# A change to a kernel

A Trainium2 kernel in Tile for eight cores. Each change is traced through the code before it is run; then its result is given, and at the end why.

## The inputs

From the reference program:

~~~python
kernel_name = 'mk_conv_attn_hybrid_d2_conv_nchw512_r4_565495'
~~~

The reference program's inputs, by name, type and shape, before any split over the cores:

~~~text
x: bfloat16 [8, 128, 16, 16]
L0_conv_wq: bfloat16 [64, 128]
L0_conv_bq: bfloat16 [64]
L0_conv_wk: bfloat16 [64, 128]
L0_conv_bk: bfloat16 [64]
L0_conv_wv: bfloat16 [128, 128]
L0_conv_wkm: bfloat16 [1, 128]
L0_conv_bkm: bfloat16 [1]
L0_conv_gamma: bfloat16 [1]
L1_attn_q_w: bfloat16 [128, 128]
L1_attn_q_b: bfloat16 [128]
L1_attn_k_w: bfloat16 [128, 128]
L1_attn_k_b: bfloat16 [128]
L1_attn_v_w: bfloat16 [128, 128]
L1_attn_v_b: bfloat16 [128]
L1_attn_out_w: bfloat16 [128, 128]
L1_attn_out_b: bfloat16 [128]
L1_ffn_router_w: bfloat16 [128, 8]
L1_ffn_w1: bfloat16 [8, 128, 256]
L1_ffn_w2: bfloat16 [8, 256, 128]
L1_ffn_w3: bfloat16 [8, 128, 256]
~~~

## The kernel

This version passes the check below. Lines that stand in the diff are not repeated here, as marked.

~~~python
import math
from concourse import bass, mybir
from concourse.libnrt import (
    PhysicalAddress,
    get_dma_mask_from_physical,
    logical_to_physical_core_id,
)
BF = mybir.dt.bfloat16
F32 = mybir.dt.float32
ALU = mybir.AluOpType
ACT = mybir.ActivationFunctionType
AX = mybir.AxisListType
def input_shard_spec():
    return {}
def kernel(tc, ins, outs):
# ... lines 16 to 45 stand in the diff
            ab[n] = load(nc.gpsimd, f"{n}_b", [128, 1], ins[f"L1_attn_{n}_b"].rearrange("(p o) -> p o", o=1))
        ob = load(nc.gpsimd, "out_b", [1, 128], ins["L1_attn_out_b"].rearrange("(o p) -> o p", o=1))
        rw = load(nc.gpsimd, "rw", [128, 8], ins["L1_ffn_router_w"][:, :])
# ... lines 49 to 287 stand in the diff
~~~

## The check

Each version is built for the chip and then run in the instruction-level simulator with its race detector on. The run must end, and the outputs must be finite and agree with the reference within bounds. A version can fail by a data race, a semaphore race, a deadlock, NaN or inf, wrong values, a read of memory that it has not written, or a refusal by the build. The simulator fills memory that was never written with NaN and refuses most reads of bytes that still belong to an earlier tile. Tile gives a tile its slot at its first write; tiles of one tag take their slots in the order in which the code first writes them, while other ready work may be reordered; a deadlock over slots is found when the kernel is built.

## Change 1, to the kernel above

~~~diff
--- before.py
+++ after.py
@@ -16,30 +16,39 @@
     nc = tc.nc
     out = outs[0]
     x = ins["x"].rearrange("b c h w -> c b (h w)")
-    pid = nc.vector.partition_id()
     with (
         tc.tile_pool(name="const", bufs=1) as cp,
         tc.tile_pool(name="work", bufs=1) as wp,
-        tc.tile_pool(name="psum", bufs=8, space=bass.MemoryType.PSUM) as pp,
+        tc.tile_pool(name="psc", bufs=4, space=bass.MemoryType.PSUM) as pc,
+        tc.tile_pool(name="psm", bufs=3, space=bass.MemoryType.PSUM) as pm,
+        tc.tile_pool(name="psy", bufs=1, space=bass.MemoryType.PSUM) as py,
     ):
-        def bank(dt=F32):
-            n = 512 if dt == F32 else 1024
-            return pp.tile([128, n], dt, tag="ps", name="ps")
+        def cbank(dt=F32):
+            return pc.tile([128, 512 if dt == F32 else 1024], dt, tag="c", name="c")
+        def mbank():
+            return pm.tile([128, 512], F32, tag="m", name="m")
+        def wt(shape, dt, name):
+            return wp.tile(shape, dt, name=name)
         def load(eng, name, shape, src, dt=BF):
             t = cp.tile(shape, dt, name=name)
             eng.dma_start(out=t[:], in_=src)
             return t
+        pid = nc.vector.partition_id()
+        nc.scalar.preload_act_table_set("natural_log_exp_and_others")
+        xh = [cp.tile([128, 4, 256], BF, name=f"xh{i}") for i in range(2)]
         wq = load(nc.sync, "wq", [64, 128], ins["L0_conv_wq"][:, :])
-        xall = cp.tile([128, 8, 256], BF, name="xall")
-        nc.scalar.dma_start(out=xall[:, 0:4, :], in_=x[:, 0:4, :])
-        nc.sync.dma_start(out=xall[:, 4:8, :], in_=x[:, 4:8, :])
-        wk = load(nc.gpsimd, "wk", [64, 128], ins["L0_conv_wk"][:, :])
+        wk = load(nc.scalar, "wk", [64, 128], ins["L0_conv_wk"][:, :])
+        nc.gpsimd.dma_start(out=xh[0][:], in_=x[:, 0:4, :])
+        nc.sync.dma_start(out=xh[1][:], in_=x[:, 4:8, :])
+        bq = load(nc.scalar, "bq", [64, 1], ins["L0_conv_bq"].rearrange("(p o) -> p o", o=1))
+        wkm = load(nc.scalar, "wkm", [128, 1], ins["L0_conv_wkm"].rearrange("o c -> c o"))
         wv = load(nc.sync, "wv", [128, 128], ins["L0_conv_wv"][:, :])
-        bq = load(nc.gpsimd, "bq", [64, 1], ins["L0_conv_bq"].rearrange("(p o) -> p o", o=1))
-        wkm = load(nc.gpsimd, "wkm", [128, 1], ins["L0_conv_wkm"].rearrange("o c -> c o"))
-        gam = load(nc.gpsimd, "gam", [128, 1], ins["L0_conv_gamma"][:].partition_broadcast(128))
-        aw = {}
-        ab = {}
+        gam = load(nc.sync, "gam", [128, 1], ins["L0_conv_gamma"][:].partition_broadcast(128))
+        ident = cp.tile([128, 128], BF, name="ident")
+        nc.vector.memset(ident[:], 1.0)
+        nc.gpsimd.affine_select(out=ident[:], in_=ident[:], compare_op=ALU.is_equal, fill=0.0,
+                                base=0, pattern=[[-1, 128]], channel_multiplier=1)
+        aw, ab = {}, {}
         for n in ("q", "k", "v", "out"):
             aw[n] = load(nc.sync, f"{n}_w", [128, 128], ins[f"L1_attn_{n}_w"][:, :])
         for n in ("q", "k", "v"):
@@ -49,239 +58,305 @@
         w1 = load(nc.sync, "w1", [128, 8, 256], ins["L1_ffn_w1"].rearrange("e d f -> d e f"))
         w3 = load(nc.sync, "w3", [128, 8, 256], ins["L1_ffn_w3"].rearrange("e d f -> d e f"))
         w2 = load(nc.sync, "w2", [128, 8, 2, 128], ins["L1_ffn_w2"].rearrange("e (p j) d -> p e j d", j=2))
-        ident = cp.tile([128, 128], BF, name="ident")
-        nc.gpsimd.memset(ident[:], 1.0)
-        nc.gpsimd.affine_select(out=ident[:], in_=ident[:], compare_op=ALU.is_equal, fill=0.0,
-                                base=0, pattern=[[-1, 128]], channel_multiplier=1)
-        identh = cp.tile([128, 128], BF, name="identh")
-        nc.vector.tensor_scalar_mul(identh[:], ident[:], 0.5)
-        identf = cp.tile([128, 128], F32, name="identf")
-        nc.vector.tensor_copy(identf[:], ident[:])
-        blk = cp.tile([128, 128], BF, name="blk")
-        nc.gpsimd.memset(blk[:], 1.0)
-        nc.gpsimd.affine_select(out=blk[:].rearrange("p (h d) -> p h d", d=16), in_=blk[:].rearrange("p (h d) -> p h d", d=16),
-                                compare_op=ALU.is_ge, fill=0.0, base=0, pattern=[[-16, 8], [0, 16]], channel_multiplier=1)
-        nc.gpsimd.affine_select(out=blk[:].rearrange("p (h d) -> p h d", d=16), in_=blk[:].rearrange("p (h d) -> p h d", d=16),
-                                compare_op=ALU.is_ge, fill=0.0, base=15, pattern=[[16, 8], [0, 16]], channel_multiplier=-1)
-        wd = cp.tile([128, 8, 128], BF, name="wd")
-        for d in range(8):
-            nc.gpsimd.tensor_scalar(wd[:, d, :], blk[:], math.cos(math.pi / 16 * d), 1.0, ALU.mult, ALU.mult)
-        ones = cp.tile([1, 128], BF, name="ones")
-        nc.vector.memset(ones[:], 1.0)
-        eps5 = cp.tile([128, 1], F32, name="eps5")
-        nc.vector.memset(eps5[:], 1e-5)
-        every = cp.tile([128, 8, 256], BF, name="every")
-        nc.gpsimd.memset(every[:], 0.0)
-        mt_ps = bank()
-        nc.tensor.matmul(mt_ps[:, 0:128], lhsT=wq[:], rhs=wk[:], start=True, stop=True)
-        nc.tensor.matmul(mt_ps[:, 128:129], lhsT=wk[:], rhs=bq[:], start=True, stop=True)
-        mt = cp.tile([128, 128], BF, name="mt")
-        nc.vector.tensor_scalar_mul(mt[:], mt_ps[:, 0:128], 0.125)
-        u = cp.tile([128, 1], F32, name="u")
-        nc.vector.scalar_tensor_tensor(u[:], mt_ps[:, 128:129], 0.125, wkm[:], ALU.mult, ALU.add)
-        wt_ps = bank(BF)
-        gamf = cp.tile([128, 1], F32, name="gamf")
-        nc.vector.tensor_copy(gamf[:], gam[:])
-        nc.tensor.transpose(wt_ps[:, 0:128], wv[:], ident[:])
-        wvT = cp.tile([128, 128], BF, name="wvT")
-        nc.vector.tensor_scalar_mul(wvT[:], wt_ps[:, 0:128], gamf[:])
-        wt2_ps = bank(BF)
-        awT = cp.tile([128, 4, 128], BF, name="awT")
-        for i, n in enumerate(("q", "k", "v", "out")):
-            nc.tensor.transpose(wt2_ps[:, i * 128:(i + 1) * 128], aw[n][:], ident[:])
-        nc.scalar.copy(awT[:].rearrange("p a b -> p (a b)"), wt2_ps[:, 0:512])
-        abf = cp.tile([128, 3], F32, name="abf")
-        for i, n in enumerate(("q", "k", "v")):
-            nc.vector.tensor_copy(abf[:, i:i + 1], ab[n][:])
-        xown = wp.tile([128, 8, 32], BF, name="xown")
-        nc.vector.tensor_copy(xown[:, 0:4, :], xall[:, 0:4, bass.ds(pid * 32, 32)])
-        nc.vector.tensor_copy(xown[:, 4:8, :], xall[:, 4:8, bass.ds(pid * 32, 32)])
-        xo = xown[:].rearrange("p b m -> p (b m)")
-        g_ps = bank()
-        nc.tensor.matmul(g_ps[:, 0:256], lhsT=mt[:], rhs=xo, start=True, stop=True)
-        g = wp.tile([128, 256], BF, name="g")
-        nc.vector.tensor_scalar_add(g[:], g_ps[:, 0:256], u[:])
-        sim = bank()
-        for b in range(8):
-            g2, j = divmod(b, 4)
-            nc.tensor.matmul(sim[32 * j:32 * j + 32, g2 * 256:(g2 + 1) * 256],
-                             lhsT=g[:, b * 32:(b + 1) * 32], rhs=xall[:, b, :], start=True, stop=True)
-        nmax = wp.tile([128, 2], F32, name="nmax")
-        nc.vector.tensor_reduce(nmax[:], sim[:].rearrange("p (g n) -> p g n", g=2), axis=AX.X, op=ALU.max, negate=True)
-        P = wp.tile([128, 2, 256], BF, name="P")
-        ssum = wp.tile([128, 2], F32, name="ssum")
-        for g2 in range(2):
-            nc.scalar.activation(P[:, g2, :], sim[:, g2 * 256:(g2 + 1) * 256], ACT.Exp, bias=nmax[:, g2:g2 + 1],
-                                 accum_out=ssum[:, g2:g2 + 1])
-        rs = wp.tile([128, 2], F32, name="rs")
-        nc.vector.reciprocal(rs[:], ssum[:])
-        vT = wp.tile([128, 8, 2, 128], BF, name="vT")
-        for q4 in range(4):
-            v_ps = bank()
-            for i in range(4):
-                b, h = divmod(q4 * 4 + i, 2)
-                nc.tensor.matmul(v_ps[:, i * 128:(i + 1) * 128], lhsT=xall[:, b, h * 128:(h + 1) * 128],
-                                 rhs=wvT[:], start=True, stop=True)
-            dst = vT[:, 2 * q4:2 * q4 + 2, :, :].rearrange("p a h o -> p (a h o)")
-            if q4 % 2:
-                nc.vector.tensor_copy(dst, v_ps[:])
-            else:
-                nc.scalar.copy(dst, v_ps[:])
-        xT_ps = bank(BF)
-        for g2 in range(2):
-            nc.tensor.transpose(xT_ps[:, g2 * 128:(g2 + 1) * 128], xo[:, g2 * 128:(g2 + 1) * 128], ident[:])
-        xT = wp.tile([128, 2, 128], BF, name="xT")
-        nc.vector.tensor_copy(xT[:].rearrange("p a b -> p (a b)"), xT_ps[:, 0:256])
-        PT = wp.tile([128, 4, 128], BF, name="PT")
-        pt_ps = bank(BF)
-        for i in range(4):
-            g2, h = divmod(i, 2)
-            nc.tensor.transpose(pt_ps[:, i * 128:(i + 1) * 128], P[:, g2, h * 128:(h + 1) * 128], ident[:])
-        nc.vector.tensor_copy(PT[:, 0:2, :].rearrange("p a b -> p (a b)"), pt_ps[:, 0:256])
-        nc.vector.tensor_copy(PT[:, 2:4, :].rearrange("p a b -> p (a b)"), pt_ps[:, 256:512])
-        x1 = wp.tile([128, 2, 128], F32, name="x1")
-        for g2 in range(2):
-            av = bank()
-            for j in range(4):
-                b = 4 * g2 + j
-                for h in range(2):
-                    nc.tensor.matmul(av[32 * j:32 * j + 32, 0:128], lhsT=PT[:, 2 * g2 + h, 32 * j:32 * j + 32],
-                                     rhs=vT[:, b, h, :], start=(h == 0), stop=(h == 1))
-            nc.vector.scalar_tensor_tensor(x1[:, g2, :], av[:, 0:128], rs[:, g2:g2 + 1], xT[:, g2, :], ALU.mult, ALU.add)
-        def layernorm(src, tag):
-            st = wp.tile([128, 2, 6], F32, name=f"st{tag}")
-            mv = wp.tile([128, 2, 2], F32, name=f"mv{tag}")
-            for g2 in range(2):
-                nc.vector.bn_stats(st[:, g2, :], src[:, g2, :])
-                nc.vector.bn_aggr(mv[:, g2, :], st[:, g2, :])
-            ln = wp.tile([128, 2], F32, name=f"ln{tag}")
-            rstd = wp.tile([128, 2], F32, name=f"rstd{tag}")
-            nc.scalar.activation(ln[:], mv[:, :, 1], ACT.Ln, bias=eps5[:])
-            nc.scalar.activation(rstd[:], ln[:], ACT.Exp, scale=-0.5)
-            xn = wp.tile([128, 2, 128], BF, name=f"xn{tag}")
-            for g2 in range(2):
-                nc.vector.tensor_scalar(xn[:, g2, :], src[:, g2, :], mv[:, g2, 0:1], rstd[:, g2:g2 + 1],
-                                        ALU.subtract, ALU.mult)
-            t_ps = bank(BF)
-            for g2 in range(2):
-                nc.tensor.transpose(t_ps[:, g2 * 128:(g2 + 1) * 128], xn[:, g2, :], ident[:])
-            xnT = wp.tile([128, 256], BF, name=f"xnT{tag}")
-            nc.vector.tensor_copy(xnT[:], t_ps[:, 0:256])
-            return xnT
-        lnT = layernorm(x1, "a")
-        qkv = {}
-        for i, n in enumerate(("k", "q", "v")):
-            wi = ("q", "k", "v").index(n)
-            ps = bank()
-            nc.tensor.matmul(ps[:, 0:256], lhsT=awT[:, wi, :], rhs=lnT[:], start=True, stop=True)
-            t = wp.tile([128, 256], BF, name=f"t_{n}")
-            if n == "q":
-                nc.vector.tensor_scalar(t[:], ps[:, 0:256], abf[:, wi:wi + 1], 0.0, ALU.add, ALU.max)
-            elif n == "k":
-                nc.scalar.activation(t[:], ps[:, 0:256], ACT.Relu, bias=abf[:, wi:wi + 1])
-            else:
-                nc.scalar.activation(t[:], ps[:, 0:256], ACT.Identity, bias=abf[:, wi:wi + 1])
-            qkv[n] = t
-        offs = [0, 256, 512, 704, 864, 1024, 1120, 1184]
-        prod = wp.tile([128, 1280], BF, name="prod")
-        den = bank()
-        num = bank()
-        T = wp.tile([128, 1280], BF, name="T")
-        sb = [bank(), bank(), bank()]
-        for d in range(8):
-            L = 256 - 32 * d
-            o = offs[d]
-            nc.vector.tensor_tensor(prod[:, o:o + L], qkv["q"][:, 32 * d:], qkv["k"][:, 0:L], ALU.mult)
-        for d in range(8):
-            L = 256 - 32 * d
-            o = offs[d]
-            bk, so = divmod(o, 512)
-            nc.tensor.matmul(sb[bk][:, so:so + L], lhsT=wd[:, d, :], rhs=prod[:, o:o + L], start=True, stop=True)
-            nc.tensor.matmul(den[:, 32 * d:256], lhsT=wd[:, d, :], rhs=prod[:, o:o + L], start=(d == 0), stop=(d == 7))
-            nc.vector.tensor_tensor(T[:, o:o + L], sb[bk][:, so:so + L], qkv["v"][:, 0:L], ALU.mult)
-        for d in range(8):
-            L = 256 - 32 * d
-            o = offs[d]
-            nc.tensor.matmul(num[:, 32 * d:256], lhsT=ident[:], rhs=T[:, o:o + L], start=(d == 0), stop=(d == 7))
-        denc = wp.tile([128, 256], F32, name="denc")
-        nc.vector.tensor_scalar_max(denc[:], den[:, 0:256], 1e-6)
-        rden = wp.tile([128, 256], F32, name="rden")
-        nc.vector.reciprocal(rden[:], denc[:])
-        att = wp.tile([128, 256], BF, name="att")
-        nc.vector.tensor_tensor(att[:], num[:, 0:256], rden[:], ALU.mult)
-        ao = bank()
-        for g2 in range(2):
-            nc.tensor.matmul(ao[:, g2 * 128:(g2 + 1) * 128], lhsT=att[:, g2 * 128:(g2 + 1) * 128], rhs=awT[:, 3, :],
-                             start=True, stop=False)
-            nc.tensor.matmul(ao[:, g2 * 128:(g2 + 1) * 128], lhsT=ones[:], rhs=ob[:], start=False, stop=True)
-        x2 = wp.tile([128, 2, 128], F32, name="x2")
-        nc.vector.tensor_tensor(x2[:].rearrange("p a b -> p (a b)"), ao[:, 0:256], x1[:].rearrange("p a b -> p (a b)"), ALU.add)
-        x2T = layernorm(x2, "b")
-        lg = bank()
-        for g2 in range(2):
-            nc.tensor.matmul(lg[:, g2 * 8:(g2 + 1) * 8], lhsT=x2T[:, g2 * 128:(g2 + 1) * 128], rhs=rw[:], start=True, stop=True)
-        m8 = wp.tile([128, 2, 8], F32, name="m8")
-        nb = wp.tile([128, 2], F32, name="nb")
-        th = wp.tile([128, 2, 8], F32, name="th")
-        mk = wp.tile([128, 2, 8], F32, name="mk")
-        for g2 in range(2):
-            nc.vector.max(m8[:, g2, :], lg[:, g2 * 8:(g2 + 1) * 8])
-        nc.vector.tensor_scalar(nb[:], m8[:, :, 0], -0.5, None, ALU.mult)
-        nc.vector.scalar_tensor_tensor(nb[:], m8[:, :, 1], -0.5, nb[:], ALU.mult, ALU.add)
-        for g2 in range(2):
-            nc.scalar.activation(th[:, g2, :], lg[:, g2 * 8:(g2 + 1) * 8], ACT.Tanh, bias=nb[:, g2:g2 + 1])
-            nc.vector.tensor_scalar(mk[:, g2, :], lg[:, g2 * 8:(g2 + 1) * 8], m8[:, g2, 1:2], None, ALU.is_ge)
-        cmb = wp.tile([128, 2, 8], BF, name="cmb")
-        nc.vector.scalar_tensor_tensor(cmb[:].rearrange("p a b -> p (a b)"), th[:].rearrange("p a b -> p (a b)"), 1.0,
-                                       mk[:].rearrange("p a b -> p (a b)"), ALU.add, ALU.mult)
-        x2s = wp.tile([128, 8, 256], BF, name="x2s")
-        for ep in range(4):
-            cb = bank()
-            for i in range(2):
-                for g2 in range(2):
-                    e = ep * 2 + i
-                    nc.tensor.matmul(cb[:, i * 256 + g2 * 128:i * 256 + (g2 + 1) * 128],
-                                     lhsT=cmb[:, g2, e:e + 1].to_broadcast([128, 128]), rhs=identh[:], start=True, stop=True)
-            for i in range(2):
-                nc.vector.tensor_tensor(x2s[:, ep * 2 + i, :], cb[:, i * 256:(i + 1) * 256], x2T[:], ALU.mult)
-        y = bank()
-        sg = wp.tile([128, 8, 512], BF, name="sg")
-        h = wp.tile([128, 8, 2, 256], BF, name="h")
-        for e in range(8):
-            gp = bank()
-            for j in range(2):
-                nc.tensor.matmul(gp[:, j * 256:(j + 1) * 256], lhsT=w1[:, e, j::2], rhs=x2T[:], start=True, stop=True)
-            nc.scalar.activation(sg[:, e, :], gp[:], ACT.Silu)
-            up = bank()
-            for j in range(2):
-                nc.tensor.matmul(up[:, j * 256:(j + 1) * 256], lhsT=w3[:, e, j::2], rhs=x2s[:, e, :], start=True, stop=True)
-            nc.vector.tensor_tensor(h[:, e, :, :].rearrange("p a b -> p (a b)"), up[:], sg[:, e, :], ALU.mult)
-            for j in range(2):
-                nc.tensor.matmul(y[:, 0:256], lhsT=w2[:, e, j, :], rhs=h[:, e, j, :],
-                                 start=(e == 0 and j == 0), stop=(e == 7 and j == 1))
-            if e == 0:
-                for g2 in range(2):
-                    nc.tensor.matmul(y[:, g2 * 128:(g2 + 1) * 128], lhsT=x2[:, g2, :], rhs=identf[:], start=False, stop=False)
-        nc.vector.tensor_copy(every[:, 0, :], y[:, 0:256])
-        fin = wp.tile([128, 8, 256], BF, name="fin")
-        with tc.collective(replica_groups=[list(range(8))], shared_outs=[every[:]], sems=1) as cc:
-            (recv,) = cc.sems
-            for arm in tc.SwitchCoreId([mybir.EngineType.Pool]):
-                rank = arm.logical % 8
-                base = arm.logical - rank
-                def phys(r):
-                    return logical_to_physical_core_id(base + r, arm.node_id_4)
-                if rank == 0:
-                    cc.wait_entry_barrier(synchronizes=[every[:]])
-                    n = sum(bin(get_dma_mask_from_physical(phys(r), phys(0))).count("1") for r in range(1, 8))
-                    cc.wait_inc(recv, n, acquire=[every[:]])
+        every = [cp.tile([128, 8, 128], BF, name=f"every{i}") for i in range(2)]
+        for i in range(2):
+            nc.vector.memset(every[i][:], 0.0)
+        with tc.collective(replica_groups=[list(range(8))], shared_outs=[every[0][:], every[1][:]], sems=2) as cc:
+            blk = cp.tile([128, 128], BF, name="blk")
+            nc.vector.memset(blk[:], 1.0)
+            b3 = blk[:].rearrange("p (h d) -> p h d", d=16)
+            nc.gpsimd.affine_select(out=b3, in_=b3, compare_op=ALU.is_ge, fill=0.0, base=0,
+                                    pattern=[[-16, 8], [0, 16]], channel_multiplier=1)
+            nc.gpsimd.affine_select(out=b3, in_=b3, compare_op=ALU.is_ge, fill=0.0, base=15,
+                                    pattern=[[16, 8], [0, 16]], channel_multiplier=-1)
+            wd = cp.tile([128, 8, 128], BF, name="wd")
+            for d in range(8):
+                nc.gpsimd.tensor_scalar(wd[:, d, :], blk[:], math.cos(math.pi / 16 * d), 1.0, ALU.mult, ALU.mult)
+            identh = cp.tile([128, 128], BF, name="identh")
+            nc.gpsimd.tensor_scalar(identh[:], ident[:], 0.5, 1.0, ALU.mult, ALU.mult)
+            identf = cp.tile([128, 128], F32, name="identf")
+            nc.gpsimd.tensor_copy(identf[:], ident[:])
+            ones = cp.tile([1, 128], BF, name="ones")
+            nc.vector.memset(ones[:], 1.0)
+            eps5 = cp.tile([128, 1], F32, name="eps5")
+            nc.vector.memset(eps5[:], 1e-5)
+            mhalf = cp.tile([128, 1], F32, name="mhalf")
+            nc.vector.memset(mhalf[:], -0.5)
+            kpad = cp.tile([128, 352], BF, name="kpad")
+            vpad = cp.tile([128, 352], BF, name="vpad")
+            nc.vector.memset(kpad[:, 0:96], 0.0)
+            nc.vector.memset(vpad[:, 0:96], 0.0)
+            mt_ps = cbank()
+            nc.tensor.matmul(mt_ps[:, 0:128], lhsT=wq[:], rhs=wk[:], start=True, stop=True)
+            nc.tensor.matmul(mt_ps[:, 128:129], lhsT=wk[:], rhs=bq[:], start=True, stop=True)
+            mt = cp.tile([128, 128], BF, name="mt")
+            nc.vector.tensor_scalar_mul(mt[:], mt_ps[:, 0:128], 0.125)
+            u = cp.tile([128, 1], F32, name="u")
+            nc.vector.scalar_tensor_tensor(u[:], mt_ps[:, 128:129], 0.125, wkm[:], ALU.mult, ALU.add)
+            gamf = cp.tile([128, 1], F32, name="gamf")
+            nc.vector.tensor_copy(gamf[:], gam[:])
+            wvT = cp.tile([128, 128], BF, name="wvT")
+            awT = cp.tile([128, 4, 128], BF, name="awT")
+            abf = cp.tile([128, 3], F32, name="abf")
+            rwf = cp.tile([128, 8], F32, name="rwf")
+            def prep_wv():
+                ps = cbank(BF)
+                nc.tensor.transpose(ps[:, 0:128], wv[:], ident[:])
+                nc.vector.tensor_scalar_mul(wvT[:], ps[:, 0:128], gamf[:])
+            def prep_attn():
+                ps = cbank(BF)
+                for i, n in enumerate(("q", "k", "v", "out")):
+                    nc.tensor.transpose(ps[:, i * 128:(i + 1) * 128], aw[n][:], ident[:])
+                nc.scalar.copy(awT[:].rearrange("p a b -> p (a b)"), ps[:, 0:512])
+                for i, n in enumerate(("q", "k", "v")):
+                    nc.gpsimd.tensor_copy(abf[:, i:i + 1], ab[n][:])
+                nc.gpsimd.tensor_copy(rwf[:], rw[:])
+            def rstd_act(var, tag):
+                ln = wt([128, 1], F32, f"ln{tag}")
+                r = wt([128, 1], F32, f"rstd{tag}")
+                nc.scalar.activation(ln[:], var, ACT.Ln, bias=eps5[:])
+                nc.scalar.activation(r[:], ln[:], ACT.Exp, scale=-0.5)
+                return r
+            def rstd_pool(var, tag):
+                ve = wt([128, 1], F32, f"ve{tag}")
+                r = wt([128, 1], F32, f"rstd{tag}")
+                nc.vector.tensor_scalar_add(ve[:], var, 1e-5)
+                nc.gpsimd.tensor_tensor(r[:], ve[:], mhalf[:], ALU.pow)
+                return r
+            def stats(src, tag):
+                st = wt([128, 6], F32, f"st{tag}")
+                mv = wt([128, 2], F32, f"mv{tag}")
+                nc.vector.bn_stats(st[:], src)
+                nc.vector.bn_aggr(mv[:], st[:])
+                return mv
+            X1, X2, X2T, CMB = {}, {}, {}, {}
+            def l0(h):
+                xs = xh[h]
+                xo = wt([128, 4, 32], BF, f"xo{h}")
+                nc.vector.tensor_copy(xo[:], xs[:, :, bass.ds(pid * 32, 32)])
+                xof = xo[:].rearrange("p b m -> p (b m)")
+                g_ps = cbank()
+                nc.tensor.matmul(g_ps[:, 0:128], lhsT=mt[:], rhs=xof, start=True, stop=True)
+                g = wt([128, 128], BF, f"g{h}")
+                nc.vector.tensor_scalar_add(g[:], g_ps[:, 0:128], u[:])
+                sim = cbank()
+                for j in range(4):
+                    nc.tensor.matmul(sim[32 * j:32 * j + 32, 0:256], lhsT=g[:, j * 32:(j + 1) * 32], rhs=xs[:, j, :],
+                                     start=True, stop=True)
+                nmax = wt([128, 1], F32, f"nmax{h}")
+                nc.vector.tensor_reduce(nmax[:], sim[:, 0:256], axis=AX.X, op=ALU.max, negate=True)
+                P = wt([128, 256], BF, f"P{h}")
+                ssum = wt([128, 1], F32, f"ssum{h}")
+                nc.scalar.activation(P[:], sim[:, 0:256], ACT.Exp, bias=nmax[:], accum_out=ssum[:])
+                rs = wt([128, 1], F32, f"rs{h}")
+                nc.vector.reciprocal(rs[:], ssum[:])
+                if h == 0:
+                    prep_wv()
+                vT = wt([128, 4, 2, 128], BF, f"vT{h}")
+                for p in range(2):
+                    v_ps = cbank()
+                    for i in range(4):
+                        j, hh = divmod(p * 4 + i, 2)
+                        nc.tensor.matmul(v_ps[:, i * 128:(i + 1) * 128], lhsT=xs[:, j, hh * 128:(hh + 1) * 128],
+                                         rhs=wvT[:], start=True, stop=True)
+                    dst = vT[:, 2 * p:2 * p + 2, :, :].rearrange("p a h o -> p (a h o)")
+                    if p:
+                        nc.vector.tensor_copy(dst, v_ps[:])
+                    else:
+                        nc.scalar.copy(dst, v_ps[:])
+                xT_ps = cbank(BF)
+                nc.tensor.transpose(xT_ps[:, 0:128], xof, ident[:])
+                xT = wt([128, 128], BF, f"xT{h}")
+                nc.scalar.copy(xT[:], xT_ps[:, 0:128])
+                pt_ps = cbank(BF)
+                for i in range(2):
+                    nc.tensor.transpose(pt_ps[:, i * 128:(i + 1) * 128], P[:, i * 128:(i + 1) * 128], ident[:])
+                PT = wt([128, 2, 128], BF, f"PT{h}")
+                nc.vector.tensor_copy(PT[:].rearrange("p a b -> p (a b)"), pt_ps[:, 0:256])
+                av = cbank()
+                for j in range(4):
+                    for i in range(2):
+                        nc.tensor.matmul(av[32 * j:32 * j + 32, 0:128], lhsT=PT[:, i, 32 * j:32 * j + 32],
+                                         rhs=vT[:, j, i, :], start=(i == 0), stop=(i == 1))
+                x1 = wt([128, 128], F32, f"x1{h}")
+                nc.vector.scalar_tensor_tensor(x1[:], av[:, 0:128], rs[:], xT[:], ALU.mult, ALU.add)
+                X1[h] = x1
+            def attn(h):
+                x1 = X1[h]
+                mv = stats(x1[:], f"a{h}")
+                r = rstd_act(mv[:, 1:2], f"a{h}")
+                xn = wt([128, 128], BF, f"xn{h}")
+                nc.vector.tensor_scalar(xn[:], x1[:], mv[:, 0:1], r[:], ALU.subtract, ALU.mult)
+                t_ps = cbank(BF)
+                nc.tensor.transpose(t_ps[:, 0:128], xn[:], ident[:])
+                lT = wt([128, 128], BF, f"lT{h}")
+                nc.vector.tensor_copy(lT[:], t_ps[:, 0:128])
+                if h == 0:
+                    prep_attn()
+                o = 96 + 128 * h
+                q = wt([128, 128], BF, f"q{h}")
+                ps = cbank()
+                for i in range(3):
+                    nc.tensor.matmul(ps[:, i * 128:(i + 1) * 128], lhsT=awT[:, i, :], rhs=lT[:], start=True, stop=True)
+                nc.vector.tensor_scalar(q[:], ps[:, 0:128], abf[:, 0:1], 0.0, ALU.add, ALU.max)
+                nc.scalar.activation(kpad[:, o:o + 128], ps[:, 128:256], ACT.Relu, bias=abf[:, 1:2])
+                nc.scalar.activation(vpad[:, o:o + 128], ps[:, 256:384], ACT.Identity, bias=abf[:, 2:3])
+                nd = 4 if h == 0 else 8
+                def win(t, r0, n):
+                    a = t[:, 32 * r0:32 * r0 + 128]
+                    return bass.AP(a.tensor, a.offset, [a.ap[0], [32, n], [1, 128]])
+                prod = wt([128, nd, 128], BF, f"prod{h}")
+                T = wt([128, nd, 128], BF, f"T{h}")
+                qb = q[:].unsqueeze(1).to_broadcast([128, 4, 128])
+                for r0 in range(0, nd, 4):
+                    nc.vector.tensor_tensor(prod[:, r0:r0 + 4, :], qb, win(kpad, r0, 4), ALU.mult)
+                small = cbank()
+                for r in range(nd):
+                    d = nd - 1 - r
+                    nc.tensor.matmul(small[:, 0:8], lhsT=prod[:, r, :], rhs=wd[:, d, ::16], start=(r == 0), stop=(r == nd - 1))
+                rd = wt([128, 8], F32, f"rd{h}")
+                nc.vector.reciprocal(rd[:], small[:, 0:8])
+                nc.vector.tensor_scalar_min(rd[:], rd[:], 1e6)
+                rb_ps = cbank()
+                nc.tensor.matmul(rb_ps[:, 0:128], lhsT=rd[:].unsqueeze(2).to_broadcast([128, 8, 16]), rhs=identf[:],
+                                 start=True, stop=True)
+                rb = wt([128, 128], F32, f"rb{h}")
+                nc.scalar.copy(rb[:], rb_ps[:, 0:128])
+                for r0 in range(0, nd, 4):
+                    s_ps = cbank()
+                    for i in range(4):
+                        nc.tensor.matmul(s_ps[:, i * 128:(i + 1) * 128], lhsT=wd[:, nd - 1 - r0 - i, :], rhs=prod[:, r0 + i, :],
+                                         start=True, stop=True)
+                    nc.vector.tensor_tensor(T[:, r0:r0 + 4, :], s_ps[:].rearrange("p (a b) -> p a b", b=128), win(vpad, r0, 4),
+                                            ALU.mult)
+                num = cbank()
+                for r in range(nd):
+                    nc.tensor.matmul(num[:, 0:128], lhsT=ident[:], rhs=T[:, r, :], start=(r == 0), stop=(r == nd - 1))
+                att = wt([128, 128], BF, f"att{h}")
+                nc.vector.tensor_tensor(att[:], num[:, 0:128], rb[:], ALU.mult)
+                ao = cbank()
+                nc.tensor.matmul(ao[:, 0:128], lhsT=ones[:], rhs=ob[:], start=True, stop=False)
+                nc.tensor.matmul(ao[:, 0:128], lhsT=att[:], rhs=awT[:, 3, :], start=False, stop=True)
+                x2 = wt([128, 128], F32, f"x2{h}")
+                nc.vector.tensor_tensor(x2[:], ao[:, 0:128], x1[:], ALU.add)
+                X2[h] = x2
+            def router(h):
+                x2 = X2[h]
+                mv = stats(x2[:], f"b{h}")
+                r = rstd_act(mv[:, 1:2], f"b{h}") if h == 0 else rstd_pool(mv[:, 1:2], f"b{h}")
+                xn = wt([128, 128], F32, f"yn{h}")
+                nc.vector.tensor_scalar(xn[:], x2[:], mv[:, 0:1], r[:], ALU.subtract, ALU.mult)
+                t_ps = cbank()
+                nc.tensor.transpose(t_ps[:, 0:128], xn[:], identf[:])
+                x2T = wt([128, 128], BF, f"x2T{h}")
+                nc.vector.tensor_copy(x2T[:], t_ps[:, 0:128])
+                x2Tf = wt([128, 128], F32, f"x2Tf{h}")
+                nc.vector.tensor_copy(x2Tf[:], t_ps[:, 0:128])
+                X2T[h] = x2T
+                lg = cbank()
+                nc.tensor.matmul(lg[:, 0:8], lhsT=x2Tf[:], rhs=rwf[:], start=True, stop=True)
+                m8 = wt([128, 8], F32, f"m8{h}")
+                nc.vector.max(m8[:], lg[:, 0:8])
+                nb = wt([128, 1], F32, f"nb{h}")
+                nc.vector.tensor_scalar(nb[:], m8[:, 0:1], m8[:, 1:2], -0.5, ALU.add, ALU.mult)
+                th = wt([128, 8], F32, f"th{h}")
+                nc.scalar.activation(th[:], lg[:, 0:8], ACT.Tanh, bias=nb[:])
+                mk = wt([128, 8], F32, f"mk{h}")
+                nc.vector.tensor_scalar(mk[:], lg[:, 0:8], m8[:, 1:2], None, ALU.is_ge)
+                cmb = wt([128, 8], BF, f"cmb{h}")
+                nc.vector.scalar_tensor_tensor(cmb[:], th[:], 1.0, mk[:], ALU.add, ALU.mult)
+                CMB[h] = cmb
+            Y, XS, MINE = {}, {}, {}
+            def combine(h, half):
+                if half == 0:
+                    XS[h] = wt([128, 8, 128], BF, f"xs{h}")
+                cb = mbank()
+                for i in range(4):
+                    e = half * 4 + i
+                    nc.tensor.matmul(cb[:, i * 128:(i + 1) * 128], lhsT=CMB[h][:, e:e + 1].to_broadcast([128, 128]),
+                                     rhs=identh[:], start=True, stop=True)
+                x2b = X2T[h][:].unsqueeze(1).to_broadcast([128, 4, 128])
+                dst = XS[h][:, half * 4:half * 4 + 4, :]
+                if half == 0:
+                    nc.vector.tensor_tensor(dst, cb[:].rearrange("p (a b) -> p a b", b=128), x2b, ALU.mult)
                 else:
-                    pa = PhysicalAddress.from_phys(phys(0), node_id=arm.node_id_4)
-                    cc.remote_dma(every[:, rank, :], every[:, 0, :], remote_sem=recv, pid=pa.pnc, routing_id=pa.rid,
-                                  dma_engine_mask=get_dma_mask_from_physical(arm.pa.phys, pa.phys))
-        ev = every[:].rearrange("p r (b m) -> p b r m", b=8)
-        nc.vector.tensor_copy(fin[:, 0:4, :].rearrange("p b (r m) -> p b r m", r=8), ev[:, 0:4])
-        nc.vector.tensor_copy(fin[:, 4:8, :].rearrange("p b (r m) -> p b r m", r=8), ev[:, 4:8])
-        o = out.rearrange("b c h w -> c b (h w)")
-        nc.sync.dma_start(out=o[:, 0:4, :], in_=fin[:, 0:4, :])
-        nc.scalar.dma_start(out=o[:, 4:8, :], in_=fin[:, 4:8, :])
+                    cs = wt([128, 4, 128], BF, f"cs{h}")
+                    nc.scalar.copy(cs[:].rearrange("p a b -> p (a b)"), cb[:])
+                    nc.gpsimd.tensor_tensor(dst, cs[:], x2b, ALU.mult)
+            def moe_pair(h, p):
+                if p == 0:
+                    Y[h] = py.tile([128, 512], F32, tag="y", name="y")
+                y = Y[h]
+                gp = mbank()
+                for i in range(2):
+                    for j in range(2):
+                        nc.tensor.matmul(gp[:, (2 * i + j) * 128:(2 * i + j + 1) * 128], lhsT=w1[:, 2 * p + i, j::2],
+                                         rhs=X2T[h][:], start=True, stop=True)
+                sg = wt([128, 512], BF, f"sg{h}{p}")
+                nc.scalar.activation(sg[:], gp[:], ACT.Silu)
+                if p in (0, 1):
+                    combine(h, p)
+                up = mbank()
+                for i in range(2):
+                    for j in range(2):
+                        nc.tensor.matmul(up[:, (2 * i + j) * 128:(2 * i + j + 1) * 128], lhsT=w3[:, 2 * p + i, j::2],
+                                         rhs=XS[h][:, 2 * p + i, :], start=True, stop=True)
+                hb = wt([128, 512], BF, f"hb{h}{p}")
+                nc.vector.tensor_tensor(hb[:], up[:], sg[:], ALU.mult)
+                if p == 0:
+                    nc.tensor.matmul(y[:, 0:128], lhsT=X2[h][:], rhs=identf[:], start=True, stop=False)
+                for i in range(2):
+                    for j in range(2):
+                        nc.tensor.matmul(y[:, 0:128], lhsT=w2[:, 2 * p + i, j, :],
+                                         rhs=hb[:, (2 * i + j) * 128:(2 * i + j + 1) * 128],
+                                         start=False, stop=(p == 3 and i == 1 and j == 1))
+            def finish(h):
+                MINE[h] = wt([128, 128], BF, f"mine{h}")
+                nc.vector.tensor_copy(MINE[h][:], Y[h][:, 0:128])
+            def gather(h):
+                recv = cc.sems[h]
+                for arm in tc.SwitchCoreId([mybir.EngineType.Pool]):
+                    rank = arm.logical % 8
+                    base = arm.logical - rank
+                    def phys(r):
+                        return logical_to_physical_core_id(base + r, arm.node_id_4)
+                    if rank == 0:
+                        cc.wait_entry_barrier(synchronizes=[every[h][:]])
+                        n = sum(bin(get_dma_mask_from_physical(phys(r), phys(0))).count("1") for r in range(1, 8))
+                        cc.wait_inc(recv, n, acquire=[every[h][:]])
+                    else:
+                        pa = PhysicalAddress.from_phys(phys(0), node_id=arm.node_id_4)
+                        cc.remote_dma(every[h][:, rank, :], MINE[h][:], remote_sem=recv, pid=pa.pnc, routing_id=pa.rid,
+                                      dma_engine_mask=get_dma_mask_from_physical(arm.pa.phys, pa.phys))
+            od = out.rearrange("b c h w -> c b (h w)")
+            def store(h, engs):
+                fin = wt([128, 4, 256], BF, f"fin{h}")
+                f4 = fin[:].rearrange("p b (r m) -> p b r m", r=8)
+                nc.gpsimd.tensor_copy(f4[:, :, 0, :], MINE[h][:].rearrange("p (b m) -> p b m", b=4))
+                ev = every[h][:].rearrange("p r (b m) -> p b r m", b=4)
+                n = len(engs)
+                for i, (ce, de) in enumerate(engs):
+                    sl = slice(i * 4 // n, (i + 1) * 4 // n)
+                    for b in range(sl.start, sl.stop):
+                        cpf = ce.copy if ce is nc.scalar else ce.tensor_copy
+                        cpf(f4[:, b, 1:8, :], ev[:, b, 1:8, :])
+                    de.dma_start(out=od[:, 4 * h + sl.start:4 * h + sl.stop, :], in_=fin[:, sl, :])
+            l0(0)
+            attn(0)
+            router(0)
+            nc.scalar.preload_act_table_set("silu_and_others")
+            l0(1)
+            attn(1)
+            router(1)
+            for p in range(4):
+                moe_pair(0, p)
+            finish(0)
+            moe_pair(1, 0)
+            moe_pair(1, 1)
+            gather(0)
+            store(0, [(nc.gpsimd, nc.sync)])
+            moe_pair(1, 2)
+            moe_pair(1, 3)
+            finish(1)
+            gather(1)
+            store(1, [(nc.vector, nc.sync), (nc.scalar, nc.scalar)])
~~~

### Trace

1. The diff, hunk by hunk.
   - Pools: one 8-buffer PSUM pool becomes "psc" (4), "psm" (3) and "psy" (1), with tags c, m and y.
   - Loads: `xall` splits into `xh[0]` and `xh[1]`, each [128,4,256]. DMA queues are shuffled. `ident` is built earlier and activation table sets are preloaded.
   - `every` becomes two [128,8,128] tiles, and the collective has `sems=2` and wraps everything after the loads, `ident` and the memsets of `every`.
   - Constants: `mhalf`, `kpad` and `vpad` [128,352] are new, and `identh` and `identf` move to Pool.
   - Compute is cut into halves of 4 batch entries: `l0`, `attn`, `router`, `moe_pair`.
   - `win` is a hand-built access pattern. The denominator becomes [128,8] per position, then reciprocal, cap and broadcast by matmul.
   - `rstd_pool` uses `ALU.pow` on Pool.
   - `gather` and `store` run once per half.

2. PSUM space: 4+3+1 = 8 tiles. `[128, 512]` F32 is 2 KiB and 1024 BF is 2 KiB, so each tile takes one bank and all eight banks are used.

3. Can the slots deadlock? In `l0(0)` the order on tag c is mt_ps, g_ps, sim, prep ps, v_ps, v_ps, xT_ps, pt_ps, av.
   - The fifth tile, v_ps, needs mt_ps's slot, whose readers `mt` and `u` wait only for loads.
   - The seventh, xT_ps, can take sim's slot, read by `nmax` and the Exp, both earlier. No reader waits on a later tile.
   - In `attn(1)`, `small` is read by the reciprocal before rb_ps, then s_ps twice, num, ao. Each is drained by an instruction with earlier inputs.
   - Tag m: a trip with p=0 takes gp, cb, up. gp is freed by Silu, cb by the multiply, up by `hb`.
   - Tag y: Y[1] is first written in `moe_pair(1, 0)`, after `finish(0)` in code order reads Y[0]. No cycle results.

4. Are the windows right and written?
   - h=0: o=96 and writes cover 96:224. nd=4, and r=3 reads 96:224. The start, 0:96, comes from the memsets. The highest byte read is written.
   - h=1: o=224 and writes cover 224:352. nd=8, and r=7 reads 224:352, exactly the end of the tile. The pattern keeps `a.ap[0]` as its partition step and stays inside the row.
   - Distance: for h=0, r=0 the key is m-96, so d=3, which is `nd - 1 - r`. For h=1, r=0, query 128+m against key m-96 gives 224 = 32·7, so d=7. Middle trip r=4 gives d=3. Last trip r=7 gives d=0.
   - Padding zeros make `prod` zero for absent keys.

5. The denominator: `lhsT=prod[:, r, :]`, `rhs=wd[:, d, ::16]` gives [position, head]. Column 16h of the block matrix selects head h, so 8 columns are right. Then `rd` [128,8] broadcast to [128,8,16] and multiplied by `identf` gives rb[channel, position]. Both operands are F32, and N=128 fits a bank.

6. Could a zero denominator spoil this? The old code clamped first: `tensor_scalar_max(denc[:], den[:, 0:256], 1e-6)`. The new code takes `reciprocal(rd[:], small[:, 0:8])` and then `tensor_scalar_min(rd[:], rd[:], 1e6)`.
   - q and k are both rectified and a head has 16 channels. For the first batch entry only d=0 contributes, so an exact zero is plausible.
   - Then rd holds inf for one instruction. The min turns it into 1e6 before the identity matmul, where inf times 0 would give NaN.
   - The result is the old clamp's 1e6, and num is 0 there, so att is 0. The values close. What remains is whether a transient inf is itself refused, and the stated requirement is on outputs. This stays as a residual risk.

7. PSUM accumulation: `small`, `num`, `ao` and `y` each have one open group per bank. `sim` and `av` use separate quadrants, `32 * j:32 * j + 32`, and av's pairs finish in turn. By the Trainium skill's PSUM rules, a clear covers only the bank and the quadrants written, so none cuts another sum short. In y the F32 matmul of `X2[h]` starts and the last `w2` matmul at p=3 stops.

8. Operand legality.
   - Pool never reads PSUM: `combine` half 1 copies `cb` to `cs` on ScalarE first.
   - Each VectorE two-input op has at most one PSUM tensor: T takes s_ps and vpad, att takes num and rb, hb takes up and sg.
   - The router's F32 transpose uses an F32 `xn`, `identf` and an F32 bank. `pow` gets [128,1] F32 inputs, with `mhalf` written by memset. The skill does not say which ALU ops Pool takes.

9. Router and expert values: nb = (m0+m1)·(-0.5), and 0.5(1+tanh) comes from the add of 1.0 with `identh`, as before. XS half 0 (experts 0–3) is written at p=0 and half 1 at p=1. Pair p=1 reads 2 and 3, p=2 reads 4 and 5, and p=3 reads 6 and 7, all written before. `x2T` and `x2Tf` copy the same bank.

10. The collective: `gather(h)` uses `cc.sems[h]`, so the two transfers do not share a count. Rank 0 acquires `every[h][:]`. Others send `MINE[h]` into slot `rank` (1..7) of `every[h]`.
   - Both memsets precede the collective's entry, and both tiles are in `shared_outs`.
   - Does rank 0's wait in `gather(0)` stall anyone? Senders wait for no data from rank 0, and rank 0's Pool work for pair (1,1) stands before it in code.
   - `wait_entry_barrier` is now called twice in one collective, each time naming its own tile. The printed lines show no reset of the barrier between them.

11. Output: slot 0 of `f4` is MINE, slots 1:8 come from `every`, and nothing reads slot 0 of `every`. n=1 gives slices 0:4; n=2 gives 0:2 and 2:4. DRAM rows are 4h+sl, so all 8 are covered. On other ranks slots 1..7 are memset zeros, as in the old code.

12. Table preloads: "silu_and_others" is issued before `l0(1)`, whose Exp needs another set. The skill says the compiler's back end puts a load before an activation that needs one, so this costs time only.

13. Weighing: no certain fault was found. The riskiest access is the unclamped reciprocal, closed for values by `nc.vector.tensor_scalar_min(rd[:], rd[:], 1e6)`. If it fails, a transient inf is the first candidate, then the repeated entry barrier. The forecast is a pass, with moderate confidence.

Verdict before the run: it passes the check (chance of passing: 57 in 100).

### Result

The version was refused by the build.

~~~text
AssertionError: matmul: the stationary operand (lhsT) lowers to [[8, 128], [1, 8], [0, 16]], which must be a [K, M] pattern with exactly one free dimension (got 3 dims including the partition dim); slice or rearrange lhsT so its free dims merge (the compiler back end: "RHS AP can only have one free dimension")
~~~

## Trying a fix

The build refuses a stationary operand whose pattern is [[8, 128], [1, 8], [0, 16]]. It comes from `lhsT=rd[:].unsqueeze(2).to_broadcast([128, 8, 16])`, which the change added: `rd` has rows of 8 elements on 128 partitions, the head index steps by 1 over 8, and each value repeats 16 times with step 0. Steps 1 and 0 cannot merge into one free dimension, so slicing or a rearrange of this view cannot help. Step 5 checked the product and N=128 but not this shape. A repair can supply the 128 repeated columns as stored data. The cap that follows the reciprocal can write them: VectorE reads the broadcast view and fills an F32 tile [128, 8, 16], whose free dimensions merge. The other printed stationary operands have one free dimension, `CMB[h][:, e:e + 1].to_broadcast([128, 128])` and `w1[:, 2 * p + i, j::2]` included.

~~~diff
--- before.py
+++ after.py
@@ -217,7 +217,8 @@
                 rd = wt([128, 8], F32, f"rd{h}")
                 nc.vector.reciprocal(rd[:], small[:, 0:8])
-                nc.vector.tensor_scalar_min(rd[:], rd[:], 1e6)
+                rdb = wt([128, 8, 16], F32, f"rdb{h}")
+                nc.vector.tensor_scalar_min(rdb[:], rd[:].unsqueeze(2).to_broadcast([128, 8, 16]), 1e6)
                 rb_ps = cbank()
-                nc.tensor.matmul(rb_ps[:, 0:128], lhsT=rd[:].unsqueeze(2).to_broadcast([128, 8, 16]), rhs=identf[:],
+                nc.tensor.matmul(rb_ps[:, 0:128], lhsT=rdb[:].rearrange("p a b -> p (a b)"), rhs=identf[:],
                                  start=True, stop=True)
                 rb = wt([128, 128], F32, f"rb{h}")
~~~

The stationary operand becomes 128 contiguous F32 columns, one free dimension, and column 16a+b holds the capped value of head a as before. The two new tiles take 512 bytes per partition each, 1 KiB in all, and no PSUM. Faults that the build error hid may follow: the second `wait_entry_barrier`, `ALU.pow` on Pool, the hand-built windows, or the inf that `rd` may hold before the cap. A pass is somewhat likelier than not. Chance of passing: 62 in 100.

The patched version produced NaN or inf.

~~~text
concourse.bass_interp.WorkerFailure: Worker process crashed during simulation: 1 (exit code 1), 2 (exit code 1), 3 (exit code 1), 4 (exit code 1), 5 (exit code 1), 6 (exit code 1), 7 (exit code 1), 8 (exit code 1)
Worker 1 raised bass_rust.NonfiniteError: rd0_296 has 16 nonfinite elements, 0.09765625%
(The other workers' errors are in this exception's `raised`, and on stderr.)
~~~

### A second try, on top of the first

The run shows that the first fault is gone: the kernel builds, and another fault that it hid now shows. The message names `rd0_296` with 16 nonfinite elements, 0.09765625%. That share is 16 of 16384, the 128 times 8 times 16 elements that the cap reads through the broadcast view, so it fits one entry of `rd` seen 16 times. In that entry the denominator in `small` is zero: q and k are rectified, and where only d=0 contributes a head can sum to 0. `nc.vector.reciprocal(rd[:], small[:, 0:8])` then writes inf, and the cap reads it. Step 6 named this transient inf as a residual risk. The change swapped the old order, clamp first and reciprocal second. A repair has to bound the value before the division, so the clamp at 1e-6 returns there.

~~~diff
--- before.py
+++ after.py
@@ -216,5 +216,6 @@
                     nc.tensor.matmul(small[:, 0:8], lhsT=prod[:, r, :], rhs=wd[:, d, ::16], start=(r == 0), stop=(r == nd - 1))
                 rd = wt([128, 8], F32, f"rd{h}")
-                nc.vector.reciprocal(rd[:], small[:, 0:8])
+                nc.vector.tensor_scalar_max(rd[:], small[:, 0:8], 1e-6)
+                nc.vector.reciprocal(rd[:], rd[:])
                 rdb = wt([128, 8, 16], F32, f"rdb{h}")
                 nc.vector.tensor_scalar_min(rdb[:], rd[:].unsqueeze(2).to_broadcast([128, 8, 16]), 1e6)
~~~

Every weight in `wd` is positive and the products are not negative, so the clamp touches only zero or tiny sums, as in the passing version. The reciprocal then stays near 1e6 at most, and the cap behind it reads finite numbers. Both halves use these lines, so `rd1` is covered too. No space is added. What stays open is everything after this point: the Pool `pow`, the second half, and the two gathers with their repeated entry barrier. Chance of passing: 72 in 100.

The patched version passed the check.

The run confirms both patches together for the check; nothing ran on a chip. The stored `rdb` cures the refusal and the early clamp the inf read, with nothing of the change given up; the cost is a [128, 128] F32 tile and one more VectorE instruction per half. For a zero divisor both orders are meant to end at about 1e6, so the second patch removes the inf that the check refuses; no wrong output was shown. The later `tensor_scalar_min` stays as a near-idle cap. "Every weight in `wd` is positive" is false: `affine_select` on `blk` uses `fill=0.0`, so off-block weights are 0, none negative.

## Why change 1 failed

Here 0·16 = 0 stands against an outer step of 1, so no single [step, count] pair describes the view. That the stationary operand must have exactly one free dimension comes from the build's message. Before the change the reciprocal was taken on a full [128, 256] tile and no matmul had to spread it over channels.

The second fault has its own rule: the simulator stopped at a nonfinite element in an operand that an instruction read, though the next result would have been capped and the outputs might have been finite. Where the divisor can be zero, a cap behind the reciprocal is therefore too late for this check; the divisor has to be bounded first. The starting kernel was protected by `tensor_scalar_max(denc[:], den[:, 0:256], 1e-6)`, which stood before its reciprocal.

On a chip. The build refuses this version, so no program exists and nothing reaches a chip.

The trace in hindsight. Step 5 went wrong. It took "`rd` [128,8] broadcast to [128,8,16]" and checked the head-to-channel mapping, the dtype and N=128, without asking whether TensorE takes such a view as weights. The starting kernel's `cmb[:, g2, e:e + 1].to_broadcast([128, 128])` kept one free dimension, and the contrast was visible. Step 8 is headed operand legality but never looked at the shape of `lhsT`.

Step 6 saw the second fault and let it pass as a residual risk, because "the stated requirement is on outputs". The first try's run showed that the inf is refused where it is read. Step 13's forecast of a pass was wrong. Its first candidate, the transient inf, was real but hidden behind the refused build; its second, the repeated entry barrier, is untouched in the patched version, which passes.

Steps 2, 4 and 11 hold.

To carry over. When a change feeds a broadcast or rearranged view to a matmul as `lhsT`, write out its [step, count] list and test that everything after the partition dimension merges into one free dimension. A step-0 inner dimension under a step-1 outer one does not. When a change moves a clamp behind a reciprocal whose divisor can be zero, count the inf between them as a fault under this check, even if the outputs would be finite.
